# A change to a kernel

A Trainium2 kernel in raw Bass. Each change is traced through the code before it is run; then its result is given, and at the end why.

## The inputs

From the reference program:

~~~python
kernel_name = 'mk_adj_resnorm_d4_adj_r2_419e8f'
~~~

The reference program's inputs, by name, type and shape:

~~~text
x: float32 [64, 128, 256]
adj: float32 [64, 128, 128]
nodemask: bool [64, 128]
L0_gnn_W_qkv: float32 [256, 1536]
L0_gnn_W_out: float32 [512, 256]
L0_gnn_b_out: float32 [256]
L1_gnn_W1: float32 [512, 256]
L1_gnn_b1: float32 [512]
L1_gnn_gamma: float32 [512]
L1_gnn_beta: float32 [512]
L1_gnn_W2: float32 [256, 512]
L1_gnn_b2: float32 [256]
L2_gnn_Wv: float32 [256, 256]
L2_gnn_bv: float32 [256]
L2_gnn_aw: float32 [512, 1]
L2_gnn_ab: float32 [1]
L2_gnn_Wk: float32 [3, 256, 256]
L2_gnn_bk: float32 [3, 256]
L3_gnn_W: float32 [256, 512]
~~~

## The kernel

This version passes the check below. Parts that the changes do not touch are left out, as marked.

~~~python
from contextlib import ExitStack
import concourse.bass as bass
from concourse import mybir
F32 = mybir.dt.float32
F32R = mybir.dt.float32r
BF16 = mybir.dt.bfloat16
U8 = mybir.dt.uint8
ALU = mybir.AluOpType
ACT = mybir.ActivationFunctionType
AX_X = mybir.AxisListType.X
AX_XY = mybir.AxisListType.XY
P = 128
HEADS = 8
DH = 64
MIX = 0.33
LN_EPS = 1e-5
DEG_EPS = 1e-6
DEN_EPS = 1e-12
TINY = 1.2e-38
SLOPE = 0.2
BIG = float(2.0 ** 100)
def gnn_stack_kernel(nc, x, adj, nodemask, W_qkv, W_out, b_out, W1, b1, gamma, beta, W2, b2,
                     Wv, bv, aw, ab, Wk, bk, W3, out):
    NG, N, D = x.shape
    G = 2
    ITERS = NG // G
    DC = D // P
    INNER = HEADS * DH
    IC = INNER // P
    DHID = W1.shape[0]
    HC = DHID // P
    QKB = 2 * INNER // P
    SCALE = float(DH) ** -0.5
    VX = DH + 1
    assert N == P and D == 256 and DHID == 512 and INNER == 512 and QKB == 8
    ctx = ExitStack()
    with ctx:
        free = nc.sbuf_bytes_remaining - 64
        arena = ctx.enter_context(nc.sbuf_tensor("arena", [P, free // 4], F32))
        arena_base = (nc.sbuf_base - free + 31) // 32 * 32
        place = [arena_base]
        def at(name, shape, dt=F32, keep=True):
            size = 1
            for n in shape[1:]:
                size *= n
            size *= {F32: 4, F32R: 4, BF16: 2, U8: 1}[dt]
            t = nc.alloc_sbuf_tensor_at(name, shape, dt, offset=place[0])
            place[0] += (size + 31) // 32 * 32
            assert place[0] <= arena_base + free - 32, (name, place[0])
            return t
        def pair(name, shape):
            return at(name + "_hi", shape, F32R), at(name + "_lo", shape, F32R)
# ... lines 53 to 86 left out
        HT = at("HT", [P, G, P])
        BHT = at("BHT", [P, G, P])
        DHn = at("DHn", [P, G, P])
        DHT = at("DHT", [P, G, P])
        AT = at("AT", [P, G, P])
# ... lines 92 to 165 left out
        PS = ctx.enter_context(nc.psum_tensor("PS", [P, 8, 512], F32))
        bA, bB, bD, bC, bE, bP, bQ, bR = range(8)
        def sem(name):
            return ctx.enter_context(nc.semaphore(name))
# ... lines 170 to 184 left out
        (pe_adjT, pe_xT0, pe_qk, pe_D, pe_v, pe_vo, pe_DHT, pe_AT, pe_S, pe_PT, pe_PV, pe_OT, pe_y0) = (
            sem("pe_" + n) for n in ("adjT", "xT0", "qk", "D", "v", "vo", "DHT", "AT", "S", "PT", "PV", "OT", "y0"))
        (act_adjT, act_xT0, act_gate, act_qk, act_v, act_vo, act_DHT, act_AT, act_exp, act_PT, act_OT,
         act_gT, act_adjTb) = (
            sem("act_" + n) for n in ("adjT", "xT0", "gate", "qk", "v", "vo", "DHT", "AT", "exp", "PT", "OT",
                                        "gT", "adjTb"))
        (dve_xT0, dve_HT, dve_wone, dve_m33, dve_Be, dve_Dn, dve_DH, dve_vo, dve_sub, dve_O, dve_OT, dve_y0, dve_mv0,
         dve_deg, dve_x1) = (sem("dve_" + n) for n in ("xT0", "HT", "wone", "m33", "Be", "Dn", "DH", "vo", "sub", "O", "OT", "y0",
                                                "mv0", "deg", "x1"))
        (pool_mrow, pool_mbc, pool_resid0, pool_BHT, pool_gate, pool_gT, pool_rs0) = (
            sem("pool_" + n) for n in ("mrow", "mbc", "resid0", "BHT", "gate", "gT", "rs0"))
        (pe_ax, pe_h, pe_hT, pe_y1, pe_xT2, pe_Z01, pe_Z2, pe_si, pe_T1, pe_T2, pe_xT3, pe_Z3, pe_T3) = (
# ... lines 197 to 201 left out
        (dve_ax, dve_hb, dve_mvh, dve_hT, dve_mv1, dve_xT2, dve_Z2, dve_sj, dve_al, dve_Y, dve_Yl, dve_o2,
         dve_mv2, dve_xT3, dve_zb, dve_o3, dve_mv3, dve_hn, dve_x2, dve_x3) = (
            sem("dve_" + n) for n in ("ax", "hb", "mvh", "hT", "mv1", "xT2", "Z2", "sj", "al", "Y", "Yl", "o2",
                                      "mv2", "xT3", "zb", "o3", "mv3", "hn", "x2", "x3"))
        (pool_resid1, pool_rsh, pool_rs1, pool_rs2, pool_aT, pool_z0, pool_out) = (
            sem("pool_" + n) for n in ("resid1", "rsh", "rs1", "rs2", "aT", "z0", "out"))
        dve_fstep, dve_bstep, pool_fstep, pool_bstep = (
            sem(n) for n in ("dve_fstep", "dve_bstep", "pool_fstep", "pool_bstep"))
        DVE_FSTEPS, DVE_BSTEPS, POOL_FSTEPS, POOL_BSTEPS = 7 + 3 * G, 5 + 10 * G, 1 + G, 7 * G
        class Steps:
            def __init__(self, eng, counter, i, per_group):
                self.eng, self.counter, self.i, self.per_group, self.n = eng, counter, i, per_group, 0
            def done(self, ins):
                self.n += 1
                ins.then_inc(self.counter, 1)
                self.eng.wait_ge(self.counter, self.i * self.per_group + self.n)
# ... lines 218 to 243 left out
        N_SPLITS = len(splits)
        N_COPIES = 4
        N_SMALL = 3
# ... lines 247 to 250 left out
        def set_up_done(eng):
            eng.wait_ge(set_hi, N_SPLITS)
            eng.wait_ge(set_lo, N_SPLITS)
            eng.wait_ge(set_copy, N_COPIES)
            eng.wait_ge(set_small, N_SMALL)
            eng.wait_ge(pool_const, 16)
        dve_past, pool_past = sem("dve_past"), sem("pool_past")
        def settle(eng):
            eng.sem_inc(dve_past if eng is nc.vector else pool_past, 1)
        block = ctx.enter_context(nc.Block())
        @block.sync
        def _(sp):
# ... lines 263 to 270 left out
            def load_group(i):
                sp.dma_start(adj_in[:], ag[:, bass.ds(i * G, G), :]).then_inc(a_in, 16)
                sp.dma_start(xin[:], xg[:, bass.ds(i * G, G), :]).then_inc(x_in, 16)
                sp.dma_start(mask_bc8[:], mask_rows[bass.ds(i, 1), :].rearrange("a n -> (a n)").partition_broadcast(P))\
                    .then_inc(m_in, 16)
            def used(i):
                sp.wait_ge(pe_adjT, i + 1)
                sp.wait_ge(pe_xT0, i + 1)
                sp.wait_ge(dve_deg, i + 1)
                sp.wait_ge(dve_DH, i * G + G)
                sp.wait_ge(pool_resid0, i + 1)
                sp.wait_ge(pool_mbc, i + 1)
                sp.wait_ge(pool_mrow, i * 4 + 4)
            def store_group(j):
                sp.wait_ge(pool_out, j * G + G)
                sp.dma_start(og[:, bass.ds(j * G, G), :], xout[:]).then_inc(y_out, 16)
            load_group(0)
            used(0)
            load_group(1)
            with sp.Fori(0, ITERS - 2) as j:
                used(j + 1)
                load_group(j + 2)
                store_group(j)
            store_group(ITERS - 2)
            store_group(ITERS - 1)
            sp.wait_ge(y_out, 16 * ITERS)
        @block.tensor
        def _(pe):
            def mm3(dst, lhs, rhs, start=True, stop=True):
                pe.matmul(dst, lhs[0], rhs[0], start=start, stop=False)
                pe.matmul(dst, lhs[0], rhs[1], start=False, stop=False)
                return pe.matmul(dst, lhs[1], rhs[0], start=False, stop=stop)
            def both(t, *index):
                return t[0][index], t[1][index]
            A = slice(None)
            def set_up():
                pe.wait_ge(ident_ok, 2)
                pe.wait_ge(set_flat, 1)
                for k in range(IC):
                    for c in range(DC):
                        last = pe.transpose(PS[:, bA + k // 2, (k % 2) * D + c * P:(k % 2) * D + (c + 1) * P],
                                            wv_flat[:, c, k * P:(k + 1) * P], ident[:])
                last.then_inc(set_pe, 1)
                pe.wait_ge(ld_w2, 16)
                for k in range(HC):
                    for c in range(DC):
                        last = pe.transpose(PS[:, bQ + k // 2, (k % 2) * D + c * P:(k % 2) * D + (c + 1) * P],
                                            w2_raw[:, c, k * P:(k + 1) * P], ident[:])
                last.then_inc(set_pe, 1)
                pe.wait_ge(ld_w1, 16)
                for c in range(DC):
                    for k in range(HC):
                        last = pe.transpose(PS[:, 2 + c, k * P:(k + 1) * P], w1_raw[:, k, c * P:(c + 1) * P], ident[:])
                last.then_inc(set_pe, 1)
                pe.wait_ge(ld_w3, 16)
                for c in range(DC):
                    for t in range(2):
                        for o in range(DC):
                            last = pe.transpose(PS[:, 4 + c, t * D + o * P:t * D + (o + 1) * P],
                                                w3_raw[:, o, t * D + c * P:t * D + (c + 1) * P], ident[:])
                last.then_inc(set_pe, 1)
                pe.wait_ge(set_copy, 2)
                pe.wait_ge(ld_wout, 16)
                for c in range(DC):
                    for k in range(IC):
                        last = pe.matmul(PS[:, bQ, c * D:(c + 1) * D], wvT[:, k, c * P:(c + 1) * P], wout_raw[:, k, :],
                                         start=(k == 0), stop=(k == IC - 1))
                last.then_inc(set_pe, 1)
                pe.wait_ge(set_beta, 1)
                for k in range(HC):
                    last = pe.matmul(PS[:, bR, 0:D], beta_bc[:, k, :], w2T_raw[:, k, :],
                                     start=(k == 0), stop=(k == HC - 1))
                last.then_inc(set_pe, 1)
                pe.wait_ge(set_maskf, 1)
                pe.transpose(PS[:, bA, 0:NG], maskf[:], ident[0:NG, 0:NG]).then_inc(set_pe, 1)
            def adjT_(i, j):
                pe.wait_ge(a_in, i * 16 + 16)
                if j is not None:
                    pe.wait_ge(dve_o2, j * G + G)
                for g in range(G):
                    last = pe.transpose(PS[:, bA, g * P:(g + 1) * P], adj_in[:, g, :], ident[:])
                last.then_inc(pe_adjT, 1)
            def xT0_(i, first):
                pe.wait_ge(x_in, i * 16 + 16)
                if not first:
                    pe.wait_ge(dve_y0, (i - 1) * G + 1)
                for c in range(DC):
                    for g in range(G):
                        last = pe.transpose(PS[:, bB, (c * G + g) * P:(c * G + g + 1) * P],
                                            xin[:, g, c * P:(c + 1) * P], ident[:])
                last.then_inc(pe_xT0, 1)
            def qk_(i, k):
                bank = (bC, bD)[k % 2]
                if k == 0:
                    pe.wait_ge(act_xT0, i + 1)
                    pe.wait_ge(dve_xT0, i + 1)
                    pe.wait_ge(dve_O, i * G)
                if k == 1:
                    pe.wait_ge(dve_y0, i * G)
                if k >= 2:
                    pe.wait_ge(act_qk, i * 4 + k - 1)
                for m in range(2 * k, 2 * k + 2):
                    t, h = m // 4, 2 * (m % 4)
                    for c in range(DC):
                        last = mm3(PS[:, bank, (m % 2) * G * P:(m % 2 + 1) * G * P],
                                   both(wqk, A, c, t, slice(h, h + 2)), both(xT0, A, c),
                                   start=(c == 0), stop=(c == DC - 1))
                last.then_inc(pe_qk, 1)
            def D_(i):
                pe.wait_ge(act_adjT, i + 1)
                pe.wait_ge(dve_HT, i + 1)
                pe.wait_ge(dve_wone, i + 1)
                for g in range(G):
                    last = pe.matmul(PS[:, bA, 2 * g:2 * g + 2], HT[:, g, :], wone[:, g, :], start=True, stop=True)
                last.then_inc(pe_D, 1)
            def v_(i, g):
                pe.wait_ge(act_qk, i * 4 + 4)
                bv_, bo_ = ((bB, bD), (bE, bC))[g]
                for c in range(DC):
                    last = mm3(PS[:, bv_, :], both(xT0, A, c, g), both(wvo, A, c, slice(0, INNER)),
                               start=(c == 0), stop=(c == DC - 1))
                last.then_inc(pe_v, 1)
                for c in range(DC):
                    last = mm3(PS[:, bo_, 0:D], both(xT0, A, c, g), both(wvo, A, c, slice(INNER, INNER + D)),
                               start=(c == 0), stop=(c == DC - 1))
                last.then_inc(pe_vo, 1)
            def DHT_(i):
                pe.wait_ge(dve_DH, i * G + G)
                for g in range(G):
                    last = pe.transpose(PS[:, bA, g * P:(g + 1) * P], DHn[:, g, :], ident[:])
                last.then_inc(pe_DHT, 1)
            def AT_(i):
                pe.wait_ge(act_DHT, i + 1)
                pe.wait_ge(pool_BHT, i * G + G)
                for g in range(G):
                    last = pe.matmul(PS[:, bA, g * P:(g + 1) * P], BHT[:, g, :], DHT[:, g, :], start=True, stop=True)
                last.then_inc(pe_AT, 1)
            def S_(i, t):
                if t == 0:
                    pe.wait_ge(pool_mrow, i * 4 + 4)
                pe.wait_ge(act_v, i * G + t + 1)
                pe.wait_ge(act_vo, i * G + t + 1)
                pe.wait_ge(dve_vo, i * G + t + 1)
                banks = ((bB, bD), (bC, bE))[t]
                for par in range(2):
                    p = par * DH
                    pe.matmul(PS[:, banks[par], :], mrow_l[p:p + DH, t, :],
                              mrow_r[p:p + DH, t:t + 1, :].to_broadcast([DH, HEADS // 2, P]),
                              start=True, stop=False, skip_group_check=True)
                for k in range(HEADS // 2):
                    for par in range(2):
                        p = par * DH
                        last = pe.matmul(PS[:, banks[par], k * P:(k + 1) * P], qk[p:p + DH, k, t, :],
                                         qk[p:p + DH, QKB // 2 + k, t, :], start=False,
                                         stop=(k == HEADS // 2 - 1), skip_group_check=True)
                last.then_inc(pe_S, 1)
            def PT_(i, t):
                pe.wait_ge(act_exp, i * G + t + 1)
                for h in range(HEADS):
                    last = pe.transpose(PS[:, (bB, bD)[h // 4], (h % 4) * P:(h % 4 + 1) * P], prob[:, t, h, :],
                                        ident[:])
                last.then_inc(pe_PT, 1)
            def PV_(i, t):
                if t == 0:
                    pe.wait_ge(dve_sub, i * G + G)
                    pe.wait_ge(act_v, i * G + G)
                pe.wait_ge(act_PT, i * G + t + 1)
                for slot in range(HEADS):
                    h = 2 * (slot % 4) + slot // 4
                    last = pe.matmul(PS[:, (bC, bE)[h // 4], (h % 4) * VX:(h % 4 + 1) * VX], probT[:, slot, :],
                                     vext[:, t, h, :], start=True, stop=True)
                last.then_inc(pe_PV, 1)
            def OT_(i, t, j):
                pe.wait_ge(dve_O, i * G + t + 1)
                if t == 0 and j is not None:
                    pe.wait_ge(act_Z2, j * G + 1)
                    pe.wait_ge(dve_Z2, j * G + 1)
                    pe.wait_ge(dve_sj, j * G + 1)
                for k in range(IC):
                    last = pe.transpose(PS[:, bQ, k * P:(k + 1) * P], osb[:, 2 * k:2 * k + 2, :], ident[:])
                last.then_inc(pe_OT, 1)
            def W_(i, t):
                pe.wait_ge(act_OT, i * G + t + 1)
                pe.wait_ge(dve_OT, i * G + t + 1)
                if t == 0:
                    pe.wait_ge(pool_gT, i + 1)
                dst = PS[:, (bB, bD)[t], 0:D]
                for k in range(IC):
                    mm3(dst, both(oT, A, t, k), both(wout, A, k), start=(k == 0), stop=False)
                mm3(dst, both(gT, A, t), both(vo, A, t), start=False, stop=True).then_inc(pe_y0, 1)
            def ax_(j, g):
                if g == 1:
                    pe.wait_ge(dve_o3, j * G)
                pe.wait_ge(dve_x1, j * G + g + 1)
                pe.wait_ge(act_AT, j + 1)
                for c in range(DC):
                    last = pe.matmul(PS[:, (bP, bQ)[g], c * P:(c + 1) * P], x1[:, g, c * P:(c + 1) * P], AT[:, g, :],
                                     start=True, stop=True)
                last.then_inc(pe_ax, 1)
            def h_(j, g):
                pe.wait_ge(act_ax, j * G + g + 1)
                pe.wait_ge(dve_ax, j * G + g + 1)
                for c in range(DC):
                    last = mm3(PS[:, (bR, bP)[g], :], both(axT, A, g, c), both(w1t, A, c),
                               start=(c == 0), stop=(c == DC - 1))
                last.then_inc(pe_h, 1)
            def hT_(j, g):
                pe.wait_ge(dve_hn, j * G + g + 1)
                for k in range(HC):
                    last = pe.matmul(PS[:, (bQ, bR)[g], k * P:(k + 1) * P], hid[:, g, k * P:(k + 1) * P], AT[:, g, :],
                                     start=True, stop=True)
                last.then_inc(pe_hT, 1)
            def y1_(j, g):
                pe.wait_ge(act_hT, j * G + g + 1)
                pe.wait_ge(dve_hT, j * G + g + 1)
                for k in range(HC):
                    last = mm3(PS[:, (bP, bQ)[g], 0:D], both(hT, A, g, k), both(w2t, A, k),
                               start=(k == 0), stop=(k == HC - 1))
                last.then_inc(pe_y1, 1)
            def xT_(j, src, ready, done):
                pe.wait_ge(ready, j * G + G)
                for c in range(DC):
                    for g in range(G):
                        last = pe.transpose(PS[:, bR, (c * G + g) * P:(c * G + g + 1) * P],
                                            src[:, g, c * P:(c + 1) * P], ident[:])
                last.then_inc(done, 1)
            def Z_(j, g, i):
                if g == 0:
                    pe.wait_ge(act_xT2, j + 1)
                    pe.wait_ge(dve_xT2, j + 1)
                elif i is not None:
                    pe.wait_ge(act_AT, i + 1)
                for c in range(DC):
                    last = mm3(PS[:, (bP, bR)[g], :], both(xT2, A, c, g), both(wk01, A, c),
                               start=(c == 0), stop=(c == DC - 1))
                last.then_inc(pe_Z01, 1)
                for c in range(DC):
                    last = mm3(PS[:, (bQ, bA)[g], 0:D + 2], both(xT2, A, c, g), both(wk2, A, c),
                               start=(c == 0), stop=(c == DC - 1))
                last.then_inc(pe_Z2, 1)
            def si_(j):
                pe.wait_ge(act_Z01, j * G + 1)
                for c in range(DC):
                    last = mm3(PS[:, bP, 0:G * P], both(wi, A, c), both(xT2, A, c), start=(c == 0), stop=(c == DC - 1))
                last.then_inc(pe_si, 1)
            def T1_(j, g):
                pe.wait_ge(dve_al, j + 1)
                pe.wait_ge(act_Z2, j * G + G)
                pe.wait_ge(dve_Z2, j * G + G)
                pe.wait_ge(dve_sj, j * G + G)
                pe.wait_ge(act_Z01, j * G + G)
                mm3(PS[:, (bA, bR)[g], 0:D + 2], both(alT, A, g), both(z2, A, g)).then_inc(pe_T1, 1)
            def T2_(j, g):
                pe.wait_ge(act_Y, j * G + g + 1)
                pe.wait_ge(dve_Yl, j * G + g + 1)
                mm3(PS[:, (bP, bA)[g], 0:D], both(alT, A, g), both(yT, A, g)).then_inc(pe_T2, 1)
            def Z3_(j, g):
                pe.wait_ge(act_xT3, j + 1)
                pe.wait_ge(dve_xT3, j + 1)
                for c in range(DC):
                    last = mm3(PS[:, (bP, bA)[g], :], both(xT2, A, c, g), both(w3t, A, c),
                               start=(c == 0), stop=(c == DC - 1))
                last.then_inc(pe_Z3, 1)
            def T3_(j, g):
                pe.wait_ge(pool_aT, j + 1)
                pe.wait_ge(act_za, j * G + g + 1)
                pe.wait_ge(act_zb, j * G + g + 1)
                pe.wait_ge(dve_zb, j * G + g + 1)
                mm3(PS[:, (bQ, bE)[g], 0:D], both(aT, A, g), both(zb, A, g)).then_inc(pe_T3, 1)
            def group(i, j, n):
                F, B, L = i is not None, j is not None, n is not None
                if B:
                    ax_(j, 0)
                    ax_(j, 1)
                if F:
                    qk_(i, 2)
                if B:
                    h_(j, 0)
                    h_(j, 1)
                if F:
                    qk_(i, 3)
                    D_(i)
                    v_(i, 0)
                if B:
                    hT_(j, 0)
                if F:
                    DHT_(i)
                if B:
                    hT_(j, 1)
                if F:
                    v_(i, 1)
                if B:
                    y1_(j, 0)
                    y1_(j, 1)
                if F:
                    AT_(i)
                    S_(i, 0)
                if B:
                    xT_(j, x2, dve_x2, pe_xT2)
                if F:
                    S_(i, 1)
                if B:
                    Z_(j, 0, i)
                if F:
                    PT_(i, 0)
                if B:
                    Z_(j, 1, i)
                    si_(j)
                if F:
                    PV_(i, 0)
                    PT_(i, 1)
                    OT_(i, 0, j)
                if B:
                    T1_(j, 0)
                    T1_(j, 1)
                if F:
                    PV_(i, 1)
                if B:
                    T2_(j, 0)
                    T2_(j, 1)
                if F:
                    OT_(i, 1, j)
                    W_(i, 0)
                    W_(i, 1)
                if L:
                    adjT_(n, j)
                    xT0_(n, not F)
                if B:
                    xT_(j, x3, dve_x3, pe_xT3)
                if L:
                    qk_(n, 0)
                if B:
                    Z3_(j, 0)
                    Z3_(j, 1)
                    T3_(j, 0)
                if L:
                    qk_(n, 1)
                if B:
                    T3_(j, 1)
            set_up()
            set_up_done(pe)
            group(None, None, 0)
            group(0, None, 1)
            group(1, 0, 2)
            with pe.Fori(1, ITERS - 2) as j:
                group(j + 1, j, j + 2)
            group(ITERS - 1, ITERS - 2, None)
            group(None, ITERS - 1, None)
        @block.scalar
        def _(act):
            act.dma_start(wv2_raw[:], Wv.rearrange("(c p) n -> p c n", p=P)).then_inc(ld_vec, 16)
            act.dma_start(aw_bc[:], aw.rearrange("(t n) a -> t (n a)", t=2).partition_broadcast(P)).then_inc(ld_vec, 16)
            act.dma_start(bv_bc[:], bv.partition_broadcast(P)).then_inc(ld_vec, 16)
            act.dma_start(ab_bc[:], ab.partition_broadcast(P)).then_inc(ld_vec, 16)
            act.dma_start(bk_raw[:], bk.partition_broadcast(P)).then_inc(ld_vec, 16)
            act.dma_start(bout_bc[:], b_out.partition_broadcast(P)).then_inc(ld_vec, 16)
            act.dma_start(b1_bc[:], b1.partition_broadcast(P)).then_inc(ld_vec, 16)
            act.dma_start(b2_bc[:], b2.partition_broadcast(P)).then_inc(ld_vec, 16)
            act.dma_start(gamma_c[:], gamma.rearrange("(k p) -> p k", p=P), allow_slow_non_contiguous=True).then_inc(ld_gb, 16)
            act.dma_start(beta_c[:], beta.rearrange("(k p) -> p k", p=P), allow_slow_non_contiguous=True).then_inc(ld_gb, 16)
            act.dma_start(mask8[:], nodemask).then_inc(ld_mask, 16)
            copy = ACT.Copy
            def set_up():
                def move(dst, src, n):
                    act.wait_ge(set_pe, n)
                    act.activation(dst, src, copy).then_inc(set_copy, 1)
                act.wait_ge(ld_gb, 32)
                move(wvT[:].rearrange("p (b k) d -> p b (k d)", b=2), PS[:, bA:bA + 2, :], SET_WVT)
                move(w2T_raw[:].rearrange("p (b k) d -> p b (k d)", b=2), PS[:, bQ:bQ + 2, :], SET_W2T)
                for n, (src, hi, lo, factor, (ready, value)) in enumerate(splits):
                    act.wait_ge(ready, value)
                    if factor is None:
                        act.activation(hi, src, copy).then_inc(set_hi, 1)
                    else:
                        act.activation(hi, src, copy, scale=factor).then_inc(set_hi, 1)
                move(bw_bc[:], PS[:, bR, 0:D], SET_BW)
                move(mask33[:], PS[:, bA, 0:NG], SET_MASK)
            def adjT_(i):
                act.wait_ge(pe_adjT, i + 1)
                act.wait_ge(act_adjTb, i)
                act.activation(adjT[:].rearrange("p g n -> p (g n)"), PS[:, bA, 0:G * P], copy).then_inc(act_adjT, 1)
            def xT0_(i):
                act.wait_ge(pe_xT0, i + 1)
                act.activation(xT0[0][:].rearrange("p c g n -> p (c g n)"), PS[:, bB, :], copy).then_inc(act_xT0, 1)
            def gate_(i):
                act.wait_ge(act_adjT, i + 1)
                act.wait_ge(pool_gT, i)
                act.activation(gate[:], adjT[:], ACT.Exp, scale=-1.0).then_inc(act_gate, 1)
            def gT_(i):
                act.wait_ge(pool_gate, i + 1)
                act.activation(gT[0][:], gate[:], copy).then_inc(act_gT, 1)
            def carry(i):
                act.wait_ge(dve_al, i)
                act.wait_ge(pool_aT, i)
                act.activation(adjTb[:], adjT[:], copy).then_inc(act_adjTb, 1)
            def qk_(i, k):
                act.wait_ge(pe_qk, i * 4 + k + 1)
                act.activation(qk[:, 2 * k:2 * k + 2].rearrange("p m g n -> p (m g n)"),
                               PS[:, (bC, bD)[k % 2], :], copy).then_inc(act_qk, 1)
            def v_(i, g):
                bv_, bo_ = ((bB, bD), (bE, bC))[g]
                act.wait_ge(pe_v, i * G + g + 1)
                act.activation(vext[:, g, :, 0:DH], PS[:, bv_, :].rearrange("p (h d) -> p h d", h=HEADS), copy)\
                    .then_inc(act_v, 1)
                act.wait_ge(pe_vo, i * G + g + 1)
                act.wait_ge(dve_m33, i + 1)
                act.activation(vo[0][:, g, :], PS[:, bo_, 0:D], copy, scale=m33[:, g:g + 1]).then_inc(act_vo, 1)
            def DHT_(i):
                act.wait_ge(pe_DHT, i + 1)
                act.activation(DHT[:].rearrange("p g n -> p (g n)"), PS[:, bA, 0:G * P], copy).then_inc(act_DHT, 1)
            def AT_(i):
                act.wait_ge(pe_AT, i + 1)
                act.activation(AT[:].rearrange("p g n -> p (g n)"), PS[:, bA, 0:G * P], copy).then_inc(act_AT, 1)
            def exp_(i, t):
                act.wait_ge(dve_sub, i * G + t + 1)
                act.activation(prob[:, t], prob[:, t], ACT.Exp, scale=SCALE).then_inc(act_exp, 1)
            def PT_(i, t):
                act.wait_ge(pe_PT, i * G + t + 1)
                act.activation(probT[:].rearrange("p (b k) n -> p b (k n)", b=2), PS[:, bB:bD + 1, :], copy)\
                    .then_inc(act_PT, 1)
            def OT_(i, t):
                act.wait_ge(pe_OT, i * G + t + 1)
                act.activation(oT[0][:, t].rearrange("p k n -> p (k n)"), PS[:, bQ, :], copy).then_inc(act_OT, 1)
            def u_(j, g):
                act.wait_ge(dve_Dn, j + 1)
                act.activation(resid[:, g], bw_bc[:], copy, scale=rA[:, g:g + 1]).then_inc(act_u, 1)
            def aT_(j):
                act.wait_ge(pe_T3, j * G)
                act.wait_ge(act_adjTb, j + 1)
                act.activation(aT[0][:], adjTb[:], copy).then_inc(act_aT, 1)
            def ax_(j, g):
                act.wait_ge(pe_ax, j * G + g + 1)
                act.activation(axT[0][:, g].rearrange("p c n -> p (c n)"), PS[:, (bP, bQ)[g], 0:D], copy)\
                    .then_inc(act_ax, 1)
            def relu_(j, g):
                act.wait_ge(dve_hb, j * G + g + 1)
                act.activation(hid[:, g], hid[:, g], ACT.Relu).then_inc(act_relu, 1)
            def hT_(j, g):
                act.wait_ge(pe_hT, j * G + g + 1)
                act.activation(hT[0][:, g].rearrange("p k n -> p (k n)"), PS[:, (bQ, bR)[g], :], copy)\
                    .then_inc(act_hT, 1)
            def xT_(j, pe_done, done):
                act.wait_ge(pe_done, j + 1)
                act.activation(xT2[0][:].rearrange("p c g n -> p (c g n)"), PS[:, bR, :], copy).then_inc(done, 1)
            def Z_(j, g):
                act.wait_ge(pe_Z01, j * G + g + 1)
                act.activation(z01[:, g].rearrange("p t d -> p (t d)"), PS[:, (bP, bR)[g], :], copy)\
                    .then_inc(act_Z01, 1)
                act.wait_ge(pe_Z2, j * G + g + 1)
                act.activation(z2[0][:, g, 0:D], PS[:, (bQ, bA)[g], 0:D], copy).then_inc(act_Z2, 1)
            def E_(j, g):
                act.wait_ge(pe_si, j + 1)
                act.wait_ge(dve_sj, j * G + g + 1)
                src = PS[:, bP, g * P:(g + 1) * P]
                act.activation(e1[:, g], src, ACT.Exp, bias=sj[:, g, 0:1]).then_inc(act_E, 1)
                act.activation(e2[:, g], src, ACT.Exp, bias=sj[:, g, 1:2], scale=SLOPE).then_inc(act_E, 1)
            def Y_(j, g):
                act.wait_ge(dve_Y, j * G + g + 1)
                act.activation(yT[0][:, g], yv[:, g], copy).then_inc(act_Y, 1)
            def Z3_(j, g):
                act.wait_ge(pe_Z3, j * G + g + 1)
                act.activation(zb[0][:, g], PS[:, (bP, bA)[g], D:2 * D], copy).then_inc(act_zb, 1)
                act.activation(za[:, g], PS[:, (bP, bA)[g], 0:D], copy).then_inc(act_za, 1)
            def group(i, j, n):
                F, B, L = i is not None, j is not None, n is not None
                if B:
                    ax_(j, 0)
                    ax_(j, 1)
                if F:
                    qk_(i, 1)
# ... lines 741 to 805 left out
        def _(dve):
            def f32(t):
                return t.bitcast(F32)
# ... lines 809 to 836 left out
            def low_part(lo, src, hi, hi_ready, value, done):
                dve.wait_ge(hi_ready, value)
                dve.tensor_tensor(lo, src, f32(hi), ALU.subtract).then_inc(done, 1)
            def stats(step, src, n, g, done):
                step.done(dve.bn_stats(st[:, n, g], src))
                settle(dve)
                dve.bn_aggr(mv[:, n, g], st[:, n, g]).then_inc(done, 1)
            def normalise(dst, src, n, g, scale_ready, value, done):
                dve.wait_ge(scale_ready, value)
                dve.tensor_scalar(dst, src, mv[:, n, g, 0:1], rs[:, n, g, 1:2], ALU.subtract, ALU.mult)\
                    .then_inc(done, 1)
            def front(i):
                step = Steps(dve, dve_fstep, i, DVE_FSTEPS)
                def xT0_():
                    low_part(xT0[1][:].rearrange("p c g n -> p (c g n)"), PS[:, bB, :],
                             xT0[0][:].rearrange("p c g n -> p (c g n)"), act_xT0, i + 1, dve_xT0)
# ... lines 853 to 876 left out
                def vo_(g):
                    dve.wait_ge(act_vo, i * G + g + 1)
                    dve.scalar_tensor_tensor(vo[1][:, g], PS[:, (bD, bC)[g], 0:D], m33[:, g:g + 1], f32(vo[0][:, g]),
                                             ALU.mult, ALU.subtract).then_inc(dve_vo, 1)
                def scores(t):
                    dve.wait_ge(pe_S, i * G + t + 1)
                    return (PS[:, bB:bD + 1, :], PS[:, bC:bE + 1, :])[t].rearrange("p b (h n) -> p b h n", n=P)
                def max_(t):
                    s = scores(t)
                    step.done(dve.tensor_reduce(m8[:, t].rearrange("p (b h) -> p b h", b=2), s, AX_X, ALU.max))
                def sub_(t):
                    s = scores(t)
                    m = m8[:, t].rearrange("p (b h) -> p b h", b=2).unsqueeze(3).to_broadcast([P, 2, HEADS // 2, P])
                    dve.tensor_tensor(prob[:, t].rearrange("p (b h) n -> p b h n", b=2), s, m, ALU.subtract)\
                        .then_inc(dve_sub, 1)
                def O_(t):
                    dve.wait_ge(pe_PV, i * G + t + 1)
                    o = PS[:, bC:bE + 1, 0:HEADS // 2 * VX].rearrange("p b (h d) -> p b h d", d=VX)
                    step.done(dve.reciprocal(rl[:, t], o[:, :, :, DH]))
                    dve.tensor_tensor(osb[:].rearrange("p (b h) d -> p b h d", b=2), o[:, :, :, 0:DH],
                                      rl[:, t].unsqueeze(3).to_broadcast([P, 2, HEADS // 2, DH]), ALU.mult)\
                        .then_inc(dve_O, 1)
                def OT_(t):
                    low_part(oT[1][:, t].rearrange("p k n -> p (k n)"), PS[:, bQ, :],
                             oT[0][:, t].rearrange("p k n -> p (k n)"), act_OT, i * G + t + 1, dve_OT)
                def y0_(t):
                    dve.wait_ge(pe_y0, i * G + t + 1)
                    dve.wait_ge(pool_resid0, i + 1)
                    dve.tensor_tensor(ys0[:, t], PS[:, (bB, bD)[t], 0:D], ys0[:, t], ALU.add).then_inc(dve_y0, 1)
                    dve.wait_ge(dve_y0, i * G + t + 1)
                    stats(step, ys0[:, t], NORM0, t, dve_mv0)
                def x1_(t):
                    normalise(x1[:, t], ys0[:, t], NORM0, t, pool_rs0, i * G + t + 1, dve_x1)
                return step, xT0_, incidence, Dn_, vo_, max_, sub_, O_, OT_, y0_, x1_
            def back(j):
                step = Steps(dve, dve_bstep, j, DVE_BSTEPS)
                def ax_(g):
                    low_part(axT[1][:, g].rearrange("p c n -> p (c n)"), PS[:, (bP, bQ)[g], 0:D],
                             axT[0][:, g].rearrange("p c n -> p (c n)"), act_ax, j * G + g + 1, dve_ax)
                def hb_(g):
                    dve.wait_ge(pe_h, j * G + g + 1)
                    dve.tensor_tensor(hid[:, g], PS[:, (bR, bP)[g], :], b1_bc[:], ALU.add).then_inc(dve_hb, 1)
                def hstats_(g):
                    dve.wait_ge(act_relu, j * G + g + 1)
                    stats(step, hid[:, g], NORMH, g, dve_mvh)
                def hn_(g):
                    normalise(hid[:, g], hid[:, g], NORMH, g, pool_rsh, j * G + g + 1, dve_hn)
                def hT_(g):
                    low_part(hT[1][:, g].rearrange("p k n -> p (k n)"), PS[:, (bQ, bR)[g], :],
                             hT[0][:, g].rearrange("p k n -> p (k n)"), act_hT, j * G + g + 1, dve_hT)
                def y1_(g):
                    dve.wait_ge(pe_y1, j * G + g + 1)
                    dve.wait_ge(pool_resid1, j * G + g + 1)
                    dve.wait_ge(pool_out, j * G)
                    step.done(dve.tensor_tensor(ysb[:, g], PS[:, (bP, bQ)[g], 0:D], resid[:, g], ALU.add))
                    stats(step, ysb[:, g], NORM1, g, dve_mv1)
                def x2_(g):
                    normalise(x2[:, g], ysb[:, g], NORM1, g, pool_rs1, j * G + g + 1, dve_x2)
                def xT_(hi_ready, done):
                    low_part(xT2[1][:].rearrange("p c g n -> p (c g n)"), PS[:, bR, :],
                             xT2[0][:].rearrange("p c g n -> p (c g n)"), hi_ready, j + 1, done)
                def Z_(g):
                    low_part(z2[1][:, g, 0:D], PS[:, (bQ, bA)[g], 0:D], z2[0][:, g, 0:D], act_Z2, j * G + g + 1,
                             dve_Z2)
                    s = PS[:, (bQ, bA)[g], D:D + 1]
                    step.done(dve.tensor_tensor(sj[:, g, 0:1], s, gate_c[:], ALU.add))
                    dve.tensor_scalar(sj[:, g, 1:2], sj[:, g, 0:1], SLOPE, None, ALU.mult).then_inc(dve_sj, 1)
                def al_():
                    dve.wait_ge(act_E, j * 2 * G + 2 * G)
                    step.done(dve.tensor_tensor(al[:], e1[:], e2[:], ALU.max))
                    dve.wait_ge(act_adjTb, j + 1)
                    step.done(dve.tensor_tensor(al[:], al[:], adjTb[:], ALU.mult))
                    step.done(dve.tensor_copy(alT[0][:], al[:]))
                    dve.tensor_tensor(alT[1][:], al[:], f32(alT[0][:]), ALU.subtract).then_inc(dve_al, 1)
                def Y_(g):
                    dve.wait_ge(pe_T1, j * G + g + 1)
                    dve.wait_ge(act_Z01, j * G + g + 1)
                    b = (bA, bR)[g]
                    step.done(dve.tensor_scalar(den[:, g:g + 1], PS[:, b, D:D + 1], DEN_EPS, None, ALU.add))
                    step.done(dve.reciprocal(rden[:, g:g + 1], den[:, g:g + 1]))
                    dve.scalar_tensor_tensor(yv[:, g], PS[:, b, 0:D], rden[:, g:g + 1], z01[:, g, 1], ALU.mult,
                                             ALU.add)\
                        .then_inc(dve_Y, 1)
                def Yl_(g):
                    low_part(yT[1][:, g], yv[:, g], yT[0][:, g], act_Y, j * G + g + 1, dve_Yl)
                def o2_(g):
                    dve.wait_ge(pe_T2, j * G + g + 1)
                    dve.wait_ge(pool_z0, j * G + g + 1)
                    dve.scalar_tensor_tensor(ysb[:, g], PS[:, (bP, bA)[g], 0:D], rden[:, g:g + 1], z01[:, g, 0],
                                             ALU.mult, ALU.add).then_inc(dve_o2, 1)
                    dve.wait_ge(dve_o2, j * G + g + 1)
                    step.done(dve.scalar_tensor_tensor(ysb[:, g], ysb[:, g], 0.0, x2[:, g], ALU.max, ALU.add))
                    stats(step, ysb[:, g], NORM2, g, dve_mv2)
                def x3_(g):
                    normalise(x3[:, g], ysb[:, g], NORM2, g, pool_rs2, j * G + g + 1, dve_x3)
                def deg_():
                    step.done(dve.tensor_scalar(degb[:], degf[:], DEG_EPS, None, ALU.max))
                    step.done(dve.reciprocal(degb[:], degb[:]))
                def zb_(g):
                    dve.wait_ge(act_za, j * G + g + 1)
                    low_part(zb[1][:, g], PS[:, (bP, bA)[g], D:2 * D], zb[0][:, g], act_zb, j * G + g + 1, dve_zb)
                def o3_(g):
                    dve.wait_ge(pe_T3, j * G + g + 1)
                    dve.scalar_tensor_tensor(ysb[:, g], PS[:, (bQ, bE)[g], 0:D], degb[:, g:g + 1], za[:, g],
                                             ALU.mult, ALU.add).then_inc(dve_o3, 1)
                    dve.wait_ge(dve_o3, j * G + g + 1)
                    step.done(dve.scalar_tensor_tensor(ysb[:, g], ysb[:, g], 0.0, x3[:, g], ALU.max, ALU.add))
                    stats(step, ysb[:, g], NORM3, g, dve_mv3)
                return (step, ax_, hb_, hstats_, hn_, hT_, y1_, x2_, xT_, Z_, al_, Y_, Yl_, o2_, x3_, deg_, zb_,
                        o3_)
            def group(i, j, n):
                F, B, L = i is not None, j is not None, n is not None
                if F:
                    fstep, _, incidence, Dn_, vo_, max_, sub_, O_, fOT_, y0_, x1_ = front(i)
                if B:
                    (bstep, ax_, hb_, hstats_, hn_, hT_, y1_, x2_, xT_, Z_, al_, Y_, Yl_, o2_, x3_, deg_, zb_,
                     o3_) = back(j)
                if B:
                    ax_(0)
                    ax_(1)
                    deg_()
                if F:
                    incidence()
                if B:
                    hb_(0)
                    hb_(1)
                    hstats_(0)
                    hstats_(1)
                    hn_(0)
                    hn_(1)
                if F:
                    Dn_()
                    vo_(0)
                if B:
                    hT_(0)
                    hT_(1)
                if F:
                    vo_(1)
                if B:
                    y1_(0)
                    y1_(1)
                    x2_(0)
                    x2_(1)
                if F:
                    max_(0)
                if B:
                    xT_(act_xT2, dve_xT2)
                if F:
                    sub_(0)
                    max_(1)
                    sub_(1)
                if B:
                    Z_(0)
                    Z_(1)
                if F:
                    O_(0)
                if B:
                    al_()
                if F:
                    fOT_(0)
                if B:
                    Y_(0)
                    Y_(1)
                    Yl_(0)
                    Yl_(1)
                if F:
                    O_(1)
                if B:
                    o2_(0)
                if F:
                    fOT_(1)
                if B:
                    o2_(1)
                    x3_(0)
                if F:
                    y0_(0)
                if B:
                    x3_(1)
                if L:
                    front(n)[1]()
                if B:
                    xT_(act_xT3, dve_xT3)
                if F:
                    y0_(1)
                    x1_(0)
                    x1_(1)
                if B:
                    zb_(0)
                    zb_(1)
                    o3_(0)
                    o3_(1)
                if F:
                    assert fstep.n == DVE_FSTEPS, fstep.n
                if B:
                    assert bstep.n == DVE_BSTEPS, bstep.n
            set_up()
            set_up_done(dve)
            group(None, None, 0)
            group(0, None, 1)
            group(1, 0, 2)
            with dve.Fori(1, ITERS - 2) as j:
                group(j + 1, j, j + 2)
            group(ITERS - 1, ITERS - 2, None)
            group(None, ITERS - 1, None)
        @block.gpsimd
        def _(pool):
            def set_up():
                pool.memset(ident[:], 0.0).then_inc(ident_ok, 1)
                pool.wait_ge(ident_ok, 1)
                pool.affine_select(out=ident[:], in_=ident[:], compare_op=ALU.not_equal, fill=1.0, base=0,
                                   pattern=[[-1, P]], channel_multiplier=1).then_inc(ident_ok, 1)
                pool.memset(vext[:, :, :, DH:VX], 1.0 / MIX).then_inc(pool_const, 1)
                pool.memset(z2[0][:, :, D:D + 2].bitcast(F32), 1.0).then_inc(pool_const, 1)
                pool.memset(z2[1][:, :, D:D + 2].bitcast(F32), 0.0).then_inc(pool_const, 1)
                pool.memset(wone[:, :, 1:2], 1.0).then_inc(pool_const, 1)
                pool.memset(wk2[0][:, :, D + 1:D + 2].bitcast(F32), 0.0).then_inc(pool_const, 1)
                pool.memset(wk2[1][:, :, D + 1:D + 2].bitcast(F32), 0.0).then_inc(pool_const, 1)
                pool.memset(mhalf[:], -0.5).then_inc(pool_const, 1)
                pool.memset(eps_c[:], LN_EPS).then_inc(pool_const, 1)
                pool.memset(mrow_l[:], 0.0).then_inc(pool_const, 1)
                pool.memset(mrow_r[:], 0.0).then_inc(pool_const, 1)
                for col, first, second in ((0, BIG, 1.0), (1, -BIG, 0.0), (2, 0.0, BIG), (3, 1.0, -BIG)):
                    pool.memset(mask_ab[:, col:col + 1], second).then_inc(pool_const, 1)
                for base in (0, DH):
                    pool.wait_ge(pool_const, 14)
                    for col, first in enumerate((BIG, -BIG, 0.0, 1.0)):
                        last = pool.memset(mask_ab[base:base + 1, col:col + 1], first)
                    last.then_inc(pool_const, 1)
            def scale(step, n, g, ready, value):
                pool.wait_ge(ready, value)
                step.done(pool.tensor_tensor(rs[:, n, g, 0:1], mv[:, n, g, 1:2], eps_c[:], ALU.add))
                return pool.tensor_tensor(rs[:, n, g, 1:2], rs[:, n, g, 0:1], mhalf[:], ALU.pow)
            def front(i):
                step = Steps(pool, pool_fstep, i, POOL_FSTEPS)
                def mask_(j):
                    pool.wait_ge(m_in, i * 16 + 16)
                    pool.wait_ge(pe_S, i * G)
                    pool.wait_ge(pool_rs0, i * G)
                    if j is not None:
                        pool.wait_ge(pool_out, j * G)
                    settle(pool)
                    for base in (0, DH):
                        rows = mask_bc8[base:base + 2, :]
                        for dst, a in ((mrow_l, 0), (mrow_r, 2)):
                            pool.tensor_scalar(dst[base:base + 2].rearrange("p g n -> p (g n)"), rows,
                                               mask_ab[base:base + 2, a:a + 1], mask_ab[base:base + 2, a + 1:a + 2],
                                               ALU.mult, ALU.add).then_inc(pool_mrow, 1)
                    pool.wait_ge(pool_mrow, i * 4 + 4)
                    settle(pool)
                    pool.tensor_copy(mbc[:], mask_bc8[:]).then_inc(pool_mbc, 1)
                def operator():
                    pool.wait_ge(dve_Be, i + 1)
                    settle(pool)
                    for g in range(G):
                        pool.tensor_scalar(BHT[:, g], HT[:, g], Be[:, g:g + 1], None, ALU.mult)\
                            .then_inc(pool_BHT, 1)
                def resid_():
                    pool.wait_ge(x_in, i * 16 + 16)
                    pool.tensor_tensor(ys0[:], xin[:], bout_bc[:].unsqueeze(1).to_broadcast([P, G, D]), ALU.add)\
                        .then_inc(pool_resid0, 1)
                def gate_():
                    pool.wait_ge(act_gate, i + 1)
                    pool.wait_ge(pool_mbc, i + 1)
                    flat = gate[:].rearrange("p g n -> p (g n)")
                    step.done(pool.tensor_tensor(gate[:], gate[:], adjT[:], ALU.add))
                    pool.tensor_tensor(flat, flat, mbc[:], ALU.mult).then_inc(pool_gate, 1)
                def gT_():
                    pool.wait_ge(act_gT, i + 1)
                    pool.tensor_tensor(gT[1][:], gate[:], gT[0][:].bitcast(F32), ALU.subtract).then_inc(pool_gT, 1)
                def rs0_(t):
                    scale(step, NORM0, t, dve_mv0, i * G + t + 1).then_inc(pool_rs0, 1)
                return step, mask_, operator, resid_, gate_, gT_, rs0_
            def back(j):
                step = Steps(pool, pool_bstep, j, POOL_BSTEPS)
                def resid_(g):
                    pool.wait_ge(act_u, j * G + g + 1)
                    step.done(pool.tensor_tensor(resid[:, g], resid[:, g], b2_bc[:], ALU.add))
                    pool.wait_ge(dve_x1, j * G + g + 1)
                    step.done(pool.tensor_tensor(resid[:, g], resid[:, g], x1[:, g], ALU.add))
                    pool.tensor_tensor(resid[:, g], resid[:, g], x1[:, g], ALU.add).then_inc(pool_resid1, 1)
                def rsh_(g):
                    scale(step, NORMH, g, dve_mvh, j * G + g + 1).then_inc(pool_rsh, 1)
                def rs1_(g):
                    scale(step, NORM1, g, dve_mv1, j * G + g + 1).then_inc(pool_rs1, 1)
                def rs2_(g):
                    scale(step, NORM2, g, dve_mv2, j * G + g + 1).then_inc(pool_rs2, 1)
                def out_(g):
                    step.done(scale(step, NORM3, g, dve_mv3, j * G + g + 1))
                    if g == 0:
                        pool.wait_ge(y_out, j * 16)
                    settle(pool)
                    pool.tensor_scalar(xout[:, g], ysb[:, g], mv[:, NORM3, g, 0:1], rs[:, NORM3, g, 1:2],
                                       ALU.subtract, ALU.mult).then_inc(pool_out, 1)
                def aT_():
                    pool.wait_ge(act_aT, j + 1)
                    pool.tensor_tensor(aT[1][:], adjTb[:], aT[0][:].bitcast(F32), ALU.subtract).then_inc(pool_aT, 1)
                def z0_(g):
                    pool.wait_ge(act_Z01, j * G + g + 1)
                    pool.tensor_tensor(z01[:, g, 0], z01[:, g, 0], bk_bc[:], ALU.add).then_inc(pool_z0, 1)
                return step, resid_, rsh_, rs1_, rs2_, out_, aT_, z0_
            def group(i, j, n):
                F, B = i is not None, j is not None
                if F:
                    fstep, mask_, operator, fresid_, gate_, gT_, rs0_ = front(i)
                if B:
                    bstep, resid_, rsh_, rs1_, rs2_, out_, aT_, z0_ = back(j)
                if F:
                    mask_(j)
                if B:
                    resid_(0)
                if F:
                    operator()
                if B:
                    rsh_(0)
                    rsh_(1)
                    resid_(1)
                if F:
                    fresid_()
                    gate_()
                    gT_()
                if B:
                    rs1_(0)
                    rs1_(1)
                    aT_()
                    z0_(0)
                    z0_(1)
                    rs2_(0)
                    rs2_(1)
                if F:
                    rs0_(0)
                    rs0_(1)
                if B:
                    out_(0)
                    out_(1)
                if F:
                    assert fstep.n == POOL_FSTEPS, fstep.n
                if B:
                    assert bstep.n == POOL_BSTEPS, bstep.n
            set_up()
            set_up_done(pool)
            group(None, None, 0)
            group(0, None, 1)
            group(1, 0, 2)
            with pool.Fori(1, ITERS - 2) as j:
                group(j + 1, j, j + 2)
            group(ITERS - 1, ITERS - 2, None)
            group(None, ITERS - 1, None)
_INS = ['x', 'adj', 'nodemask', 'L0_gnn_W_qkv', 'L0_gnn_W_out', 'L0_gnn_b_out', 'L1_gnn_W1', 'L1_gnn_b1',
        'L1_gnn_gamma', 'L1_gnn_beta', 'L1_gnn_W2', 'L1_gnn_b2', 'L2_gnn_Wv', 'L2_gnn_bv', 'L2_gnn_aw', 'L2_gnn_ab',
        'L2_gnn_Wk', 'L2_gnn_bk', 'L3_gnn_W']
def kernel(**inputs):
    import numpy as _np
    import concourse.bacc as _bacc
    from concourse import mybir as _mybir
    from concourse.bass_utils import run_bass_kernel_spmd as _run
    nc = _bacc.Bacc("TRN2", target_bir_lowering=False, num_devices=1)
    arrays, args = {}, []
    for name in _INS:
        a = _np.ascontiguousarray(inputs[name])
        if a.dtype == _np.bool_:
            a = a.view(_np.uint8)
        arrays[f"in_{name}_dram"] = a
        args.append(nc.dram_tensor(f"in_{name}_dram", a.shape, _mybir.dt.from_np(a.dtype), kind="ExternalInput").ap())
    shape = tuple(inputs["x"].shape)
    args.append(nc.dram_tensor("out_0_dram", shape, _mybir.dt.float32, kind="ExternalOutput").ap())
    gnn_stack_kernel(nc, *args)
    r = _run(nc, [arrays], core_ids=[0])
    return r.results[0]["out_0_dram"]
~~~

## The check

Each version is built for the chip and then run in the instruction-level simulator with its race detector on. The run must end, and the outputs must be finite and agree with the reference within bounds. A version can fail by a data race, a semaphore race, a deadlock, NaN or inf, wrong values, a read of memory that it has not written, or a refusal by the build. The simulator fills memory that was never written with NaN and refuses most reads of bytes that still belong to an earlier tile.

## Change 1, to the kernel above

~~~diff
--- before.py
+++ after.py
@@ -384,12 +384,12 @@
                     last = pe.matmul(PS[:, bA, 2 * g:2 * g + 2], HT[:, g, :], wone[:, g, :], start=True, stop=True)
                 last.then_inc(pe_D, 1)
             def v_(i, g):
-                pe.wait_ge(act_qk, i * 4 + 4)
                 bv_, bo_ = ((bB, bD), (bE, bC))[g]
                 for c in range(DC):
                     last = mm3(PS[:, bv_, :], both(xT0, A, c, g), both(wvo, A, c, slice(0, INNER)),
                                start=(c == 0), stop=(c == DC - 1))
                 last.then_inc(pe_v, 1)
+                pe.wait_ge(act_qk, i * 4 + 4)
                 for c in range(DC):
                     last = mm3(PS[:, bo_, 0:D], both(xT0, A, c, g), both(wvo, A, c, slice(INNER, INNER + D)),
                                start=(c == 0), stop=(c == DC - 1))
@@ -541,10 +541,10 @@
                 F, B, L = i is not None, j is not None, n is not None
                 if B:
                     ax_(j, 0)
+                if F:
+                    qk_(i, 2)
+                if B:
                     ax_(j, 1)
-                if F:
-                    qk_(i, 2)
-                if B:
                     h_(j, 0)
                     h_(j, 1)
                 if F:
@@ -1111,9 +1111,9 @@
                 def mask_(j):
                     pool.wait_ge(m_in, i * 16 + 16)
                     pool.wait_ge(pe_S, i * G)
-                    pool.wait_ge(pool_rs0, i * G)
+                    pool.wait_ge(pool_BHT, i * G + G)
                     if j is not None:
-                        pool.wait_ge(pool_out, j * G)
+                        pool.wait_ge(pool_resid1, j * G + G)
                     settle(pool)
                     for base in (0, DH):
                         rows = mask_bc8[base:base + 2, :]
@@ -1180,17 +1180,16 @@
                     fstep, mask_, operator, fresid_, gate_, gT_, rs0_ = front(i)
                 if B:
                     bstep, resid_, rsh_, rs1_, rs2_, out_, aT_, z0_ = back(j)
-                if F:
-                    mask_(j)
-                if B:
-                    resid_(0)
-                if F:
-                    operator()
                 if B:
                     rsh_(0)
                     rsh_(1)
+                if F:
+                    operator()
+                if B:
+                    resid_(0)
                     resid_(1)
                 if F:
+                    mask_(j)
                     fresid_()
                     gate_()
                     gT_()
~~~

### Trace

1. The diff by hunk.
- PE `v_`: `wait_ge(act_qk, i*4+4)` moves from before the 512-wide matmuls (bB or bE) to before the D-wide ones (bD or bC).
- PE `group`: `qk_(i, 2)` (bank bC) moves between `ax_(j, 0)` (bP) and `ax_(j, 1)` (bQ).
- Pool `mask_`: the waits `pool_rs0 >= i*G` and `pool_out >= j*G` become `pool_BHT >= i*G+G` and `pool_resid1 >= j*G+G`.
- Pool `group`: the order becomes rsh 0, rsh 1, operator, resid 0, resid 1, mask, fresid. Touched are BHT, resid, rs, mrow_l, mrow_r, mbc and ys0.

2. Is bB free when `v_(i, 0)` starts? Its last contents are the xT0 transposes. Both readers finished before `qk_(i, 0)`, which waits `act_xT0` and `dve_xT0` at i+1. ACT may still be reading qk block 3 from bD, which is a different bank. The bD write `PS[:, bo_, 0:D]` still follows `act_qk >= 4i+4`. For i=0 that is 4, for i=1 it is 8. In `v_(i, 1)` the wait was already met in `v_(i, 0)`, so bE and bC gain no freedom.

3. Does early `v_` endanger vext? ACT writes it only after `pe_v`. Old PV matmuls precede on PE, and the Trainium skill's TensorE page says matmuls complete in program order. `dve_O >= i*G` in `qk_(i, 0)` also covers the old PV. Closed.

4. `qk_(i, 2)` waits `act_qk >= 4i+1`, the ACT copy of block 0. The printed ACT group begins ax 0, ax 1, `qk_(i, 1)`, so block 0 must come earlier for this count to be in order. PE therefore does not wait on an ACT item standing behind ax 1. Bank bC held block 0 and is released by that count. The inputs xT0 were waited for at k=0. `ax_(j, 1)` keeps its waits for dve_o3, dve_x1 and act_AT, and none of them guarded bC.

5. Does operator now overwrite BHT under `AT_(i-1)`? Formerly `pe_S >= i*G` came first. With i=1, j=0, `rsh_(0)` now waits `dve_mvh >= 1`. That needs act_relu, dve_hb, pe_h(0,0), act_ax and pe_ax. `ax_` waits `act_AT >= 1`, which ACT increments after `pe_AT`. So the old BHT read is over. For a middle trip i=5, j=4 the same chain gives act_AT >= 5. At i=0 there is no earlier reader.

6. mask_ writes mrow_l and mrow_r: PE's reads are closed by the retained `pe_S >= i*G`. It writes mbc: its old reader is `gate_(i-1)`, whose `pool_gate` ACT awaited before `act_gT`, and Pool awaited that in `gT_(i-1)`. Dropping pool_rs0 leaves this ordered. PE and `gate_` still wait for the new values through pool_mrow and pool_mbc.

7. Did the dropped pool_out wait guard anything else? `out_` overwrites xout only after `y_out >= j*16`, and the store waits pool_out. NORM3's rs slot is rewritten after dve_mv3, behind DVE `y1_` with `pool_out >= j*G`. `fresid_` writes ys0 after `resid_(1)`, which still waits `dve_x1 >= j*G+2`. For j=0 that is 2, both x1 reads of ys0. Closed.

8. Counts: at i=0 mask waits pool_BHT >= 2 and operator has given 2. At i=1, j=0 the waits are 4 and pool_resid1 >= 2, both supplied earlier in the group. The last, i=ITERS-1, has the same form. All are own earlier increments, so there is no self-wait. Steps numbers itself at call time and totals stay 1+G and 7G.

9. Is there a cycle? `rsh_(0)` needs DVE through hstats_, which stands after incidence. Operator needs dve_Be. resid needs act_u, which needs dve_Dn from the previous group, and x1, also previous. y1_ on DVE needs resid1, later than hn_, which needs only rsh. PE needs pool_BHT before `S_(i, 0)` needs pool_mrow. SP's `used(i)` needs pool_mbc before loading the next group but one operand set, used only at the group's tail. A cycle would arise if incidence read mbc; its lines, and part of ACT's group, are left out. In the printed code mbc is used by `gate_` only and pool_mbc is awaited by SP and `gate_`.

10. `settle` still stands directly before each pointer-scalar operation in mask_ and operator. The cores of Pool are not a barrier to each other, but every moved operation works on aligned partitions or sits behind a completion wait.

11. The riskiest new access is operator's BHT write ahead of the pe_S wait, closed by `pe.wait_ge(act_AT, j + 1)` through dve_mvh. The residual risk is an unseen wait for the mask in incidence. The forecast is a pass.

Verdict before the run: it passes the check (chance of passing: 82 in 100).

### Result

The version passed the check.

## Why change 1 passed

A near version failed with a data race:

~~~text
RaceCondition: Serialization hazard (Pool instruction with Q7 core 4 reading SBUF partitions 64-79 then Pool instruction with Q7 core 0 reading SBUF partitions 64-79): the earlier instruction is Pool instruction #31 and engine Pool is only synchronized with Pool instructions through #29 when the current instruction issues; two Q7 cores both reading, or both writing, the same 16 SBUF partitions at the same time can corrupt data and hang the Pool engine (seen on trn2 hardware). Make the Pool engine wait for the earlier instruction's completion before it issues the current one.
Earlier instruction:
[cut]
~~~

From that version to this one:

~~~diff
--- before.py
+++ after.py
@@ -1112,7 +1112,7 @@
                     pool.wait_ge(m_in, i * 16 + 16)
                     pool.wait_ge(pe_S, i * G)
-                    pool.wait_ge(pool_rs0, i * G)
+                    pool.wait_ge(pool_BHT, i * G + G)
                     if j is not None:
-                        pool.wait_ge(pool_out, j * G)
+                        pool.wait_ge(pool_resid1, j * G + G)
                     settle(pool)
                     for base in (0, DH):
~~~

The easiest place to break is `mask_`, which now directly follows `operator()` or `resid_(1)` on Pool. Those start at partition 0, so core 4 handles partitions 64-79. The `mask_` operations with `base = DH` start at 64, so core 0 reads 64-79. The message states the rule: the earlier Pool instruction must have completed first.

The near version waited for `pool_rs0` at `i * G` and `pool_out` at `j * G`. In the first front group these are `pool_rs0 >= 0` and no `pool_out` wait, so they cover nothing just issued. Later, both counts belong to the previous group. The message finds Pool synchronized through #29 while #31 is outstanding; #31 is likely the second BHT `tensor_scalar`, though the message does not name it.

The passing version waits for `pool_BHT` at `i * G + G`, which is 2 at i=0, and for `pool_resid1` at `j * G + G`. These cover the last `operator()` and `resid_(1)` instructions. In the original kernel `mask_` opened the group, so the old counts covered the preceding `rs0_` and `out_` work.

The early bB write in `v_` holds because xT0's readers are awaited in `qk_(i, 0)`.

On a chip. No chip run of this version is shown, and a pass in the simulator leaves that open.

The trace in hindsight. The forecast was right. Steps 2 to 8 closed the buffer reuse and the counts: 2 at i=0, then 4 and 2 at i=1, j=0, all recounted correctly.

Step 10 is partly false: "settle still stands directly before each pointer-scalar operation". One `settle(pool)` precedes four operations in `mask_`, and one precedes two in `operator`. It also closed the Q7 question with "aligned partitions or sits behind a completion wait", without naming the start-64 operations or the two new waits that order them. Step 8 counted those waits but gave them no purpose.

Step 9 left `incidence` and part of ACT's group open; the pass shows no deadlock there in the simulator. Step 9 also names the wrong load: on SP, `used(i)` precedes `load_group(i + 1)`, the next group's set and not that of the next group but one.

To carry over. When a Pool operation starting at partition 64 moves behind Pool operations starting at partition 0, check that it waits for the completion count of the last one now preceding it, including on the first trip, where an old `i * G` wait is zero.
